# A change to a kernel

A Trainium2 kernel in raw Bass. Each change is traced through the code before it is run; then its result is given, and at the end why.

## The inputs

From the reference program:

~~~python
kernel_name = 'mk_gnn_resnorm_d2_gnn_r8_40231f'
_drawn_inputs = setup_inputs
def setup_inputs(seed: int=0):
    np.random.seed(seed)
    _w = jnp.asarray
    def _rec_inputs():
        import jax
        import jax.numpy as jnp
        _gk = jax.random.key(seed)
        x = -0.000202 + 1 * jax.random.normal(jax.random.fold_in(_gk, 1), (12500, 128), jnp.float32)
        src = jax.random.randint(jax.random.fold_in(_gk, 2), (200000,), 0, 12500, jnp.int32)
        dst = jax.random.randint(jax.random.fold_in(_gk, 3), (200000,), 0, 12500, jnp.int32)
        _o = jnp.argsort(dst, stable=True)
        src = src[_o]
        dst = dst[_o]
        edge_attr_128 = -8.16379e-05 + 0.999858 * jax.random.normal(jax.random.fold_in(_gk, 11), (200000, 128), jnp.float32)
        return (x, src, dst, edge_attr_128)
    x, src, dst, edge_attr_128 = _rec_inputs()
    def _L0_gnn_setup():
        import jax, jax.numpy as jnp
        import numpy as np
        N_NODES = 6250
        N_EDGES = 100000
        DIM = 128
        key = jax.random.key(seed)
        k1, k2, k3, k4, k5, k6 = jax.random.split(key, 6)
        node_emb = jax.random.normal(k1, (N_NODES, DIM), dtype=jnp.float32)
        edge_emb = jax.random.normal(k2, (N_EDGES, DIM), dtype=jnp.float32)
        W_att_w = jax.random.normal(k3, (2 * DIM,), dtype=jnp.float32) * 0.05
        W_att_b = jax.random.normal(k4, (1,), dtype=jnp.float32) * 0.05
        src = jax.random.randint(k5, (N_EDGES,), 0, N_NODES, dtype=jnp.int32)
        off = jax.random.randint(k6, (N_EDGES,), 1, N_NODES, dtype=jnp.int32)
        dst = (src + off) % N_NODES
        edge_list = jnp.stack([src, dst], axis=1)
        return {'node_emb': node_emb, 'edge_emb': edge_emb, 'W_att_w': W_att_w, 'W_att_b': W_att_b, 'edge_list': edge_list}
    _L0_gnn_all = _L0_gnn_setup()
    _L0_gnn_in = {k: v for k, v in _L0_gnn_all.items() if k in ('W_att_w', 'W_att_b')}
    del _L0_gnn_all
    def _L1_gnn_setup():
        import jax, jax.numpy as jnp
        import numpy as np
        N = 12500
        E = 200000
        IN = 128
        OUT = 128
        key = jax.random.key(seed)
        k1, k2, k3 = jax.random.split(key, 3)
        node_feature = jax.random.normal(k1, (N, IN), dtype=jnp.float32)
        edge_index = jax.random.randint(k2, (2, E), 0, N, dtype=jnp.int64)
        W = jax.random.normal(k3, (IN, OUT), dtype=jnp.float32) * (1.0 / np.sqrt(IN))
        b = jnp.zeros((OUT,), dtype=jnp.float32)
        return {'node_feature': node_feature, 'edge_index': edge_index, 'W': W, 'b': b}
    _L1_gnn_all = _L1_gnn_setup()
    _L1_gnn_in = {k: v for k, v in _L1_gnn_all.items() if k in ('W', 'b')}
    del _L1_gnn_all
    return {'x': x, 'src': src, 'dst': dst, 'edge_attr_128': edge_attr_128, 'L0_gnn_W_att_w': _L0_gnn_in['W_att_w'], 'L0_gnn_W_att_b': _L0_gnn_in['W_att_b'], 'L1_gnn_W': _L1_gnn_in['W'], 'L1_gnn_b': _L1_gnn_in['b']}
def setup_inputs(seed=0):
    import zlib
    import numpy as np
    out = dict(_drawn_inputs(seed))
    spreads = {'L1_gnn_b': (0.0, 0.1)}
    factors = {}
    for name, (base, spread) in spreads.items():
        noise = np.random.default_rng([zlib.crc32(name.encode()), seed]).standard_normal(out[name].shape)
        drawn = base * np.exp(spread * noise) if base else spread * noise
        out[name] = jnp.asarray(drawn.astype(out[name].dtype))
    for name, factor in factors.items():
        out[name] = (out[name] * factor).astype(out[name].dtype)
    return out
~~~

## The kernel

This version passes the check below. Parts that the changes do not touch are left out, as marked.

~~~python
import concourse.bass as bass
from concourse import mybir
from contextlib import ExitStack
F32, BF16, I32 = mybir.dt.float32, mybir.dt.bfloat16, mybir.dt.int32
ALU = mybir.AluOpType
ACT = mybir.ActivationFunctionType
AX = mybir.AxisListType
P = 128
N, E, D = 12500, 200000, 128
NB = -(-N // P)
LAST_NODES = N - (NB - 1) * P
T = 4
GE = P * T
G = -(-E // GE)
E_PAD = G * GE
AGAIN = E_PAD - E
# ... lines 17 to 30 stand in the diff
Q = -(-G // R)
# ... lines 32 to 38 stand in the diff
        def sb(name, shape, dt=F32):
            return ctx.enter_context(nc.sbuf_tensor(name, shape, dt))
# ... lines 41 to 44 left out
        ds = bass.ds
        SIDES = ("src", "dst")
        BEFORE = {"dst": 0, "src": S}
        given = {"src": src, "dst": dst, "edges": edge_attr}
        ordered = {"src": dram("ordered_src", (E, 1), I32), "dst": dram("ordered_dst", (E, 1), I32),
                   "edges": dram("ordered_edges", (E, D))}
        by_source = dram("rows_by_source", (E_PAD, ROW))
        notes = dram("notes_by_target", (E_PAD, 2))
        messages = dram("messages", (E_PAD, D))
        sums = {k: dram(f"sums_{k}", (S, P, ROW)) for k in ("src", "dst", "msg")}
        table = dram("projected_nodes", ((NB + 1) * P, D))
# ... lines 56 to 61 stand in the diff
        lower = sb("lower", [P, P], BF16)
        rest = sb("rest", [P, P], BF16)
# ... lines 64 to 69 stand in the diff
        nodes = sb("nodes", [P, NB, D])
        w_node = sb("w_node", [P, D])
        w_edge = sb("w_edge", [P, D])
# ... lines 73 to 94 left out
        first_node = {k: sb(f"first_node_{k}", [P, S]) for k in SIDES}
        keep = {k: sb(f"keep_{k}", [P, S]) for k in SIDES}
        drop = {k: sb(f"drop_{k}", [P, S]) for k in SIDES}
# ... lines 98 to 101 left out
        s_step = {k: sb(f"s_step_{k}", [P, S]) for k in SIDES}
        dinv = sb("dinv", [P, NB])
        deal = sb("deal", [P, U, T, ROW])
        prod = sb("prod", [P, T, D])
        picked = sb("picked", [P, 2, NB, T])
        posf = sb("posf", [P, 2, T])
        pos = sb("pos", [P, U, T], I32)
# ... lines 109 to 126 stand in the diff
        wgt = sb("wgt", [P, 2, GE])
        acc = sb("acc", [P, 3, ROW])
        both = sb("both", [P, 2, CH, ROW])
        part = {k: both[:, w, :, :] for w, k in enumerate(SIDES)}
        apart = both[:, :, :, :].rearrange("p w b f -> p (w b f)")[:, 0:OC]
# ... lines 132 to 141 stand in the diff
            if name not in sems:
                sems[name] = ctx.enter_context(nc.semaphore(name))
            return sems[name]
        def pair(view, n, k):
            return view.unsqueeze(1).to_broadcast([view.shape[0], n, k])
        def spread(view, n, k):
            return view.unsqueeze(2).to_broadcast([view.shape[0], n, k])
        def turns(i, off, m):
            return i * (U // m) + off // m
        def loaded(walk, i, off):
            steps = (S - 1 - off % U) // U + 1
            before, each = {"dst": (0, 2), "src": (2, 1), "msg": (3, 2)}[walk]
            return (turns(i, off, U) + 1) * (16 * each) + 16 * before * steps
        def rows_of(view):
            return view.rearrange("a p f -> (a p) f")
        class Chain:
            def __init__(self, eng, name, base=0):
                self.eng, self.sem, self.n = eng, sm(name), base
            def __call__(self, ins):
                self.n = self.n + 1
                ins.then_inc(self.sem, 1)
                self.eng.wait_ge(self.sem, self.n)
# ... lines 164 to 173 left out
        def _(sp):
# ... lines 175 to 196 left out
                    sp.sem_inc(sm("waited"), 1)
# ... lines 198 to 224 left out
                    sp.sem_inc(sm("waited"), 1)
                of_edges(make)
            def load_by_target(i, off):
                k, n = off % U, i * U + off
                if off >= U:
                    sp.wait_ge(sm("dst_summed"), n - (U - 1))
                    sp.wait_ge(sm("dst_scores_ready"), n - (U - 1))
                    sp.sem_inc(sm("waited"), 1)
                g = sp.value_load(group_i["dst"][0:1, ds(n, 1)], min_val=0, max_val=G - 1)
                row = sp.value_load(row_i[0:1, ds(n, 1)], min_val=0, max_val=E - GE)
                def make(a):
                    sp.dma_start(ring[:, k, :, 0:D], a["edges"][ds(row, GE), :].rearrange("(p j) f -> p j f", j=T)).then_inc(sm(f"rows_in{k}"), 16)
                of_edges(make)
                sp.dma_start(ring_note[:, k, :, :].rearrange("p j f -> p (j f)"), rows_of(note_groups[ds(g, 1), :, :])).then_inc(sm(f"rows_in{k}"), 16)
            def store_sums(walk, i, off, width):
                n, r = i * U + off, off % 3
                sp.wait_ge(sm(f"{walk}_added"), n + 1)
# ... lines 242 to 262 stand in the diff
            notes_written(0, G - 2)
# ... lines 264 to 277 stand in the diff
            sp.wait_ge(sm("dst_summed"), S)
            def load_by_source(i, off):
# ... lines 280 to 282 left out
                g = sp.value_load(group_i["src"][0:1, ds(n, 1)], min_val=0, max_val=G - 1)
                sp.dma_start(ring[:, k, :, :].rearrange("p j f -> p (j f)"), rows_of(source_groups[ds(g, 1), :, :])).then_inc(sm(f"rows_in{k}"), 16)
# ... lines 285 to 320 left out
                    sp.sem_inc(sm("waited"), 1)
# ... lines 322 to 350 left out
            with sp.Fori(0, NCH - 1) as i:
                messages_in(i, 1)
                sp.wait_ge(sm("result_ready"), i + 1)
                sp.dma_start(out[0:(NCH - 1) * CH * P, :].rearrange("(b p) f -> p b f", p=P)[:, ds(i * CH, CH), :], agg[:, :, :]).then_inc(sm("result_out"), 16)
            sp.wait_ge(sm("result_ready"), NCH)
            b0 = (NCH - 1) * CH
            sp.dma_start(out[b0 * P:(NB - 1) * P, :].rearrange("(b p) f -> p b f", p=P), agg[:, 0:CH - 1, :]).then_inc(sm("result_out"), 16)
            sp.dma_start(out[(NB - 1) * P:N, :], agg[0:LAST_NODES, CH - 1, :]).then_inc(sm("result_out"), 16)
# ... lines 359 to 361 left out
        def _(pool):
            loose = dict(allow_small_or_imprecise_dtypes=True)
            pool.iota(iota_f[:, :], [[1, P]], base=0, channel_multiplier=0, **loose).then_inc(sm("iotas"), 1)
# ... lines 365 to 370 stand in the diff
            flag = pool.to_reg(pool.value_load(flag_i[0:1, 0:1], min_val=0, max_val=P))
            with pool.If_ne(flag, 0):
                with pool.Fori(0, OC) as c:
                    pool.wait_ge(sm("order_placed"), c + 1)
                    pool.wait_ge(sm("order_in"), c * 16 + 16)
                    pool.sem_inc(sm("waited"), 1)
                    place = bass.IndirectOffsetOnAxis(ap=pos[0:OP, 0, 0:1], axis=0)
                    for what, of in (("edges", prod[0:OP, 0, :]), ("dst", pos[0:OP, 0, 1:2]), ("src", pos[0:OP, 0, 2:3])):
                        pool.indirect_dma_start(out=ordered[what][:, :], out_offset=place, in_=of, in_offset=None).then_inc(sm(f"order_out_{what}"), 16)
# ... lines 380 to 383 left out
                pool.sem_inc(sm("waited"), 1)
# ... lines 385 to 393 left out
            def store(i, off):
                n, r = i * U + off, off % 3
                pool.wait_ge(sm("src_added"), n + 1)
                pool.dma_start(rows_of(sums["src"][ds(n, 1), :, :]), acc[:, r, :]).then_inc(sm(f"src_sums_out{r}"), 16)
            with pool.Fori(0, S // U) as i:
                for k in range(U):
# ... lines 400 to 406 stand in the diff
                pool.wait_ge(sm("var_ready"), it + 1)
                pool.tensor_tensor(small[:, 7, :], small[:, 6, :], half_n[:, :], ALU.pow).then_inc(sm("rstd_ready"), 1)
            pool.wait_ge(sm("table_out"), 16 * NCH)
            pool.wait_ge(sm("no_node_out"), 16)
            def gather(i, off):
                n, k = i * U + off, off % U
                if off >= U:
                    pool.wait_ge(sm(f"msg_out{k}"), turns(i, off, U) * 16)
                pool.wait_ge(sm("sources_ready"), n + 1)
                pool.sem_inc(sm("waited"), 1)
# ... lines 417 to 427 left out
            with pool.Fori(0, NCH) as it:
                pool.wait_ge(sm("var_ready"), it + (NCH + 1))
                pool.tensor_tensor(small[:, 7, :], small[:, 6, :], half_n[:, :], ALU.pow).then_inc(sm("rstd_ready"), 1)
        @block.scalar
        def _(act):
            def pick_places(i, off):
# ... lines 434 to 440 stand in the diff
                act.wait_ge(sm("scored"), n + 1)
                if off >= U:
                    act.wait_ge(sm(f"note_out{k}"), turns(i, off, U) * 16)
                cols = ds(n * T, T)
                act.activation(deal[:, k, :, SOURCE], ids["src"][:, cols], ACT.Copy).then_inc(sm("sources_in_rows"), 1)
                act.activation(note[:, k, :, 0], deal[:, k, :, SCORE], ACT.Copy)
                act.activation(note[:, k, :, 1], ids["dst"][:, cols], ACT.Copy).then_inc(sm("notes_made"), 1)
                act.wait_ge(sm("notes_made"), n + 1)
                act.dma_start(rows_of(note_groups[ds(n, 1), :, :]), note[:, k, :, :].rearrange("p j f -> p (j f)")).then_inc(sm(f"note_out{k}"), 16)
            def exps(walk, i, off):
                n, b, c = i * U + off, off % 2, off % U
# ... lines 452 to 459 stand in the diff
                act.wait_ge(sm(f"{walk}_turned_back"), n + 1)
                if off >= 2:
                    act.wait_ge(sm(f"{walk}_summed"), n - 1)
                act.activation(wgt[:, b, :], qbank[b][:, :], ACT.Copy).then_inc(sm(f"{walk}_weights_out"), 1)
            def walk_step(walk, i, off):
                exps(walk, i, off)
# ... lines 466 to 479 stand in the diff
                walk_step("dst", 0, s)
            with act.Fori(G // U - 1, S // U - 1) as i:
                for k in range(U, 2 * U):
                    walk_step("dst", i, k)
            for s in range(S // U * U, S):
                walk_step("dst", 0, s)
# ... lines 486 to 525 left out
        def _(pe):
# ... lines 527 to 538 left out
            for w, k in enumerate(SIDES):
                for q in range(Q):
                    for j in range(T):
                        ins = pe.transpose(bank[w * Q + q][:, j * R:(j + 1) * R],
# ... lines 543 to 558 left out
            for q in range(Q):
                ins = pe.matmul(bank[1][:, 0:NB], ones[0:R, 0:P], passed[:, q, :], start=q == 0, stop=q == Q - 1)
            ins.then_inc(sm("passed_summed"), 1)
            pe.wait_ge(sm("lasts_ready"), 1)
            for w, k in enumerate(SIDES):
                ins = pe.transpose(bank[2][0:NB, w * P:(w + 1) * P], last[k][:, :], ident[:, :])
# ... lines 565 to 568 left out
            for w, k in enumerate(SIDES):
                ins = pe.matmul(bank[4 + w][:, 0:S], ones[0:NB, 0:P], done[0:NB, w, :], start=True, stop=True)
            ins.then_inc(sm("steps_ready"), 1)
            pe.wait_ge(sm("step_blocks_ready"), 1)
            for w, k in enumerate(SIDES):
                ins = pe.matmul(bank[w][:, 0:S], s_nodeT[0:NB, :], done[0:NB, w, :], start=True, stop=True)
            ins.then_inc(sm("step_scores_ready"), 1)
# ... lines 576 to 580 left out
            def count_on(i, off):
                n, b = i * U + off, off % 2
                pe.wait_ge(sm("places_picked"), n + 1)
# ... lines 584 to 600 stand in the diff
                pe.wait_ge(sm(f"{walk}_weights_ready"), n + 1)
                if off >= 2:
                    pe.wait_ge(sm(f"{walk}_weights_out"), n - 1)
                for j in range(T):
                    ins = pe.transpose(qbank[b][:, j * P:(j + 1) * P], wT[:, b, j * P:(j + 1) * P], ident[:, :])
                ins.then_inc(sm(f"{walk}_turned_back"), 1)
            def sum_rows(walk, i, off):
                n, b = i * U + off, off % 2
                pe.wait_ge(sm(f"{walk}_weights_out"), n + 1)
# ... lines 610 to 635 stand in the diff
                walk_step("dst", 0, s)
            with pe.Fori(G // U - 1, S // U - 1) as i:
# ... lines 638 to 645 stand in the diff
            with pe.Fori(0, S // U - 1) as i:
# ... lines 647 to 654 stand in the diff
                    ins = pe.transpose(tbank[j // T][:, j % T * P:(j % T + 1) * P], sq[:, j, :], ident[:, :])
                ins.then_inc(sm("result_turned"), 1)
                pe.wait_ge(sm("result_copied"), it + 1)
                for j in range(CH):
                    ins = pe.matmul(qbank[j // T][:, j % T * P:(j % T + 1) * P], wT[:, j // T, j % T * P:(j % T + 1) * P], w_proj[:, :], start=True, stop=True)
                ins.then_inc(sm("projection_ready"), 1)
            def sum_messages(i, off):
                n, b = i * U + off, off % 2
                pe.wait_ge(sm("msg_hot"), n + 1)
# ... lines 664 to 670 stand in the diff
            with pe.Fori(0, (S - 2) // U) as i:
                for k in range(2, U + 2):
                    sum_messages(i, k)
        @block.vector
        def _(dve):
            c = Chain(dve, "setup")
# ... lines 677 to 681 left out
            dve.memset(nodes[P // 2:P, NB - 1, :], 0.0)
            dve.memset(agg[:, 0, :], 0.0).then_inc(sm("pads_set"), 1)
# ... lines 684 to 696 stand in the diff
            c(dve.tensor_tensor(lifted[:, :], below[:, :], lower[:, :], ALU.subtract))
            c(dve.tensor_scalar(first_of[:, :], iota_p[:, :], float(AGAIN_P), None, ALU.is_lt))
            c(dve.tensor_scalar(spare[:, :], spare[:, :], first_of[:, 0:1], None, ALU.mult))
            c(dve.tensor_scalar(first_of[:, :], iota_p[:, :], float(P), None, ALU.mult))
            dve.sem_inc(sm("constants_ready"), 1)
            dve.wait_ge(sm("check_in"), 64)
            c(dve.tensor_tensor(apart[:, 0:CHECK + TAIL_C], here[:, 0:CHECK + TAIL_C], there[:, 0:CHECK + TAIL_C], ALU.is_gt))
            dve.reduce_max(unsorted[:, :], apart[:, 0:CHECK + TAIL_C], AX.X).then_inc(sm("apart_ready"), 1)
            dve.wait_ge(sm("flag_summed"), 1)
            dve.tensor_copy(flag_i[0:1, 0:1], bank[0][0:1, 0:1]).then_inc(sm("flag_ready"), 1)
# ... lines 707 to 741 left out
            c(dve.tensor_scalar(ends_i[:, :], lying["dst"][:, :, GE - 1], LOG_P, None, ALU.arith_shift_right))
# ... lines 743 to 745 left out
            for w, k in enumerate(SIDES):
                for q in range(Q):
                    dve.wait_ge(sm("numbers_turned"), w * Q + q + 1)
                    ins = dve.tensor_copy(ids[k][:, q * R * T:(q + 1) * R * T].rearrange("p (g j) -> p j g", j=T),
# ... lines 750 to 755 left out
            c(dve.tensor_copy(here[:, 0:width], ids["src"][:, :]))
# ... lines 757 to 787 left out
            c(dve.tensor_copy(last["src"][:, :], cum_i[:, :]))
            dve.wait_ge(sm("passed_summed"), 1)
            c(dve.tensor_copy(last["dst"][:, :], bank[1][:, 0:NB]))
# ... lines 791 to 795 left out
            for w, k in enumerate(SIDES):
                c(dve.tensor_copy(last_col[k][0:NB, :], bank[2][0:NB, w * P:w * P + 1]))
                ins = dve.tensor_scalar(done[0:NB, w, :], iota_s[0:NB, :], last_col[k][0:NB, 0:1], None, ALU.is_gt)
# ... lines 799 to 802 left out
            for w, k in enumerate(SIDES):
# ... lines 804 to 810 left out
                dve.sem_inc(sm("tables_ready"), 1)
                ins = dve.tensor_scalar(done[0:NB, w, :], first_node[k][0:NB, :], first_of[0:NB, 0:1], None, ALU.is_equal)
            ins.then_inc(sm("step_blocks_ready"), 1)
            dve.wait_ge(sm("step_scores_ready"), 1)
            for w, k in enumerate(SIDES):
                c(dve.tensor_copy(s_step[k][:, :], bank[w][:, 0:S]))
            dve.sem_inc(sm("step_scores_out"), 1)
# ... lines 818 to 826 stand in the diff
                if off >= U:
                    dve.wait_ge(sm(f"dealt{k}"), turns(i, off, U) * (16 * T))
                dve.reduce_sum(posf[:, b, :], picked[:, b, :, :].rearrange("p b j -> p j b"), AX.X).then_inc(sm("place_summed"), 1)
                dve.wait_ge(sm("place_summed"), n + 1)
                if final:
# ... lines 832 to 906 stand in the diff
                walk_step("dst", 0, s)
            with dve.Fori(G // U - 1, S // U - 1) as i:
# ... lines 909 to 917 stand in the diff
                walk_step("src", 0, s)
            with dve.Fori(0, S // U - 1) as i:
# ... lines 920 to 938 stand in the diff
                    c(dve.tensor_tensor(part[k][:, :, :], part[k][:, :, :], spread(scale2[:, w, :], CH, ROW), ALU.mult))
                c(dve.tensor_tensor(part["src"][:, :, :], part["src"][:, :, :], part["dst"][:, :, :], ALU.add))
                weight = part["src"][:, :, ONE]
                dve.wait_ge(sm("dinv_ready"), it + 1)
                dve.tensor_scalar(dinv[:, chunk], small[:, 0, :], 1.0, None, ALU.mult)
                c(dve.scalar_tensor_tensor(small[:, 1, :], weight, 0.0, weight, ALU.is_equal, ALU.add))
                c(dve.reciprocal(small[:, 2, :], small[:, 1, :]))
# ... lines 946 to 948 left out
                c(dve.tensor_tensor(agg[:, :, :], part["src"][:, :, 0:D], spread(small[:, 2, :], CH, D), ALU.mult))
# ... lines 950 to 968 left out
                dve.tensor_tensor(agg[:, T:CH, :], qbank[1][:, 0:(CH - T) * P].rearrange("p (j f) -> p j f", f=D),
                                  spread(dinv[:, ds(it * CH + T, CH - T)], CH - T, D), ALU.mult).then_inc(sm("projected"), 1)
            first_nodes(0, 0)
            with dve.Fori(0, NCH - 1) as i:
                first_nodes(i, 1)
            def hot_targets(i, off):
                n, b, k = i * U + off, off % 2, off % U
                dve.wait_ge(sm(f"rows_in{k}"), loaded("msg", i, off))
                dve.tensor_scalar(local[:, b, :], ring_note[:, k, :, 1], first_node["dst"][:, ds(n, 1)], None, ALU.subtract).then_inc(sm("msg_local"), 1)
# ... lines 978 to 984 stand in the diff
                if off >= 3:
                    dve.wait_ge(sm(f"msg_sums_out{r}"), turns(i, off, 3) * 16)
                if off >= 1:
                    dve.wait_ge(sm("msg_added"), n)
                dve.scalar_tensor_tensor(acc[:, r, 0:D], acc[:, (off - 1) % 3, 0:D], keep["dst"][:, ds(n, 1)], obank[b][:, 0:D], ALU.mult, ALU.add).then_inc(sm("msg_added"), 1)
# ... lines 990 to 1010 left out
                c(dve.tensor_tensor(sq[:, :, :], part["src"][:, :, 0:D], part["dst"][:, :, 0:D], ALU.add))
# ... lines 1012 to 1044 left out
~~~

## The check

Each version is built for the chip and then run in the instruction-level simulator with its race detector on. The run must end, and the outputs must be finite and agree with the reference within bounds. A version can fail by a data race, a semaphore race, a deadlock, NaN or inf, wrong values, a read of memory that it has not written, or a refusal by the build. The simulator fills memory that was never written with NaN and refuses most reads of bytes that still belong to an earlier tile.

## Change 1, to the kernel above

~~~diff
--- before.py
+++ after.py
@@ -17,14 +17,15 @@
 AGAIN_P = AGAIN // T
 S = G + NB - 1
 ROW = D + 4
-SCORE, SOURCE, TARGET, ONE = D, D + 1, D + 2, D + 3
+ONE, SCORE, SOURCE = D, D + 1, D + 2
+LEAST, DEGREE = D + 1, D + 2
 NO_NODE = NB * P
 BIG = 1e30
 FLOOR = -1e20
 SLOPE, EPS = 0.2, 1e-5
 LIFT = 2.0 ** 20
 U = 6
-LAG = 3
+LAG = 5
 CH = 7
 NCH = NB // CH
 R = 98
@@ -32,7 +33,7 @@
 OP, OC = 125, 1600
 LOG_P, LOG_GE = P.bit_length() - 1, GE.bit_length() - 1
 assert AGAIN_P * T == AGAIN and NB % CH == 0 and OP * OC == E and E < LIFT and NB < R + 1
-assert (S - 2) % U == 0 and U % 2 == 0 and U % 3 == 0 and (G - U) % U == 1 and (S - G + 1) % U == 2
+assert (S - 2) % U == 0 and U % 2 == 0 and U % 3 == 0 and (G - 2 * U) % U == 1 and (S - G + 1) % U == 2
 def resnorm_gnn_kernel(nc, x, src, dst, edge_attr, att_w, att_b, w1, b1, out):
     ctx = ExitStack()
     with ctx:
@@ -56,6 +57,7 @@
         iota_f = sb("iota_f", [P, P])
         iota_p = sb("iota_p", [P, 1])
         iota_s = sb("iota_s", [P, S])
+        iota_n = sb("iota_n", [P, P, T], BF16)
         iota_b = sb("iota_b", [P, NB, T], BF16)
         ident = sb("ident", [P, P])
         lifted = sb("lifted", [P, P], BF16)
@@ -64,6 +66,7 @@
         below = sb("below", [P, P])
         ones = sb("ones", [P, 512])
         onesb = sb("onesb", [P, P], BF16)
+        counts = sb("counts", [P, 2], BF16)
         half_n = sb("half_n", [P, CH])
         minus_lift = sb("minus_lift", [P, 1])
         spare = sb("spare", [P, T])
@@ -109,18 +112,19 @@
         note = sb("note", [P, U, T, 2])
         ring = sb("ring", [P, U, T, ROW])
         ring_note = sb("ring_note", [P, U, T, 2])
-        local = sb("local", [P, 2, T])
-        away = sb("away", [P, 2, T, P], BF16)
-        masked = sb("masked", [P, 2, T, P])
+        local = sb("local", [P, 2, T], BF16)
+        away = sb("away", [P, U, P, T], BF16)
+        masked = sb("masked", [P, 2, P, T])
+        hot_rows = masked[:, :, :, :].rearrange("p b n j -> p b (n j)").rearrange("p b (j n) -> p b j n", j=T)
         mx = sb("mx", [P, U])
         top = sb("top", [P, U])
         zneg = sb("zneg", [P, U])
-        state = sb("state", [P, U, 2])
+        ztop = sb("ztop", [P, U])
+        least = sb("least", [P, U])
         bias_hi = sb("bias_hi", [P, U])
         bias_lo = sb("bias_lo", [P, U])
         shift = sb("shift", [P, U])
         corr = sb("corr", [P, U])
-        members = sb("members", [P, U])
         exp_hi = sb("exp_hi", [P, 2, GE])
         exp_lo = sb("exp_lo", [P, 2, GE])
         wT = sb("wT", [P, 2, GE])
@@ -132,10 +136,10 @@
         small = sb("small", [P, 8, CH])
         scale2 = sb("scale2", [P, 2, CH])
         agg = sb("agg", [P, CH, D])
-        sq = sb("sq", [P, CH, D])
+        sq = exp_lo[:, :, :].rearrange("p b e -> p (b e)")[:, 0:CH * D].rearrange("p (b f) -> p b f", f=D)
         bank = [pb(f"bank{i}", [P, 512]) for i in range(8)]
-        tbank, qbank, obank = bank[0:2], bank[2:4], bank[4:6]
-        dbank, placebank = bank[6], bank[7]
+        tbank, qbank, obank = (bank[0], bank[1], bank[6]), bank[2:4], bank[4:6]
+        placebank = bank[7]
         places = placebank[:, 0:NB * T]
         sems = {}
         def sm(name):
@@ -242,21 +246,23 @@
                 sp.dma_start(rows_of(sums[walk][ds(n, 1), :, 0:width]), acc[:, r, 0:width]).then_inc(sm(f"{walk}_sums_out{r}"), 16)
             def notes_written(i, off):
                 sp.wait_ge(sm(f"note_out{off % U}"), (turns(i, off, U) + 1) * 16)
+                if off >= U:
+                    sp.sem_inc(sm("waited"), 1)
             def merged(i, off):
                 if not isinstance(i, int) or off + 2 < G:
                     edges(i, off + 2)
                 if off >= 2:
                     notes_written(i, off - 2)
                     load_by_target(i, off - 2)
-                if off >= U:
-                    store_sums("dst", i, off - U, ROW)
+                if off >= LAG + 3:
+                    store_sums("dst", i, off - (LAG + 3), ROW)
             sp.wait_ge(sm("tables_ready"), 2)
             edges(0, 0)
             edges(0, 1)
-            for n in range(U):
+            for n in range(2 * U):
                 merged(0, n)
-            with sp.Fori(0, (G - U) // U - 1) as i:
-                for k in range(U, 2 * U):
+            with sp.Fori(0, (G - 2 * U) // U - 1) as i:
+                for k in range(2 * U, 3 * U):
                     merged(i, k)
             for n in range(G - 1 - U, G):
                 merged(0, n)
@@ -264,14 +270,14 @@
             notes_written(0, G - 1)
             def rest_step(i, off):
                 load_by_target(i, off)
-                store_sums("dst", i, off - (U - 2), ROW)
+                store_sums("dst", i, off - (LAG + 1), ROW)
             rest_step(0, G - 2)
             with sp.Fori(G // U - 1, S // U - 1) as i:
                 for k in range(U, 2 * U):
                     rest_step(i, k)
             for s in range(S // U * U, S):
                 rest_step(0, s)
-            for s in range(S - (U - 2), S):
+            for s in range(S - (LAG + 1), S):
                 store_sums("dst", 0, s, ROW)
             for k in range(U):
                 sp.wait_ge(sm(f"dealt{k}"), ((G - 1 - k) // U + 1) * (16 * T))
@@ -365,6 +371,7 @@
             pool.iota(iota_p[:, :], [[0, 1]], base=0, channel_multiplier=1, **loose).then_inc(sm("iotas"), 1)
             pool.iota(iota_s[:, :], [[1, S]], base=0, channel_multiplier=0, **loose).then_inc(sm("iotas"), 1)
             pool.iota(iota_b[:, :, :], [[1, NB], [0, T]], base=0, channel_multiplier=0, **loose).then_inc(sm("iotas"), 1)
+            pool.iota(iota_n[:, :, :], [[1, P], [0, T]], base=0, channel_multiplier=0, **loose).then_inc(sm("iotas"), 1)
             pool.iota(spare[:, :], [[1, T]], base=E, channel_multiplier=T, **loose).then_inc(sm("iotas"), 1)
             pool.memset(half_n[:, :], -0.5).then_inc(sm("iotas"), 1)
             pool.wait_ge(sm("flag_ready"), 1)
@@ -400,7 +407,7 @@
                     store(i, k)
             for s in range(S // U * U, S):
                 store(0, s)
-            pool.wait_ge(sm("iotas"), 6)
+            pool.wait_ge(sm("iotas"), 7)
             with pool.Fori(0, NCH) as it:
                 pool.wait_ge(sm("deg_ready"), it + 1)
                 pool.tensor_tensor(small[:, 0, :], small[:, 3, :], half_n[:, :], ALU.pow).then_inc(sm("dinv_ready"), 1)
@@ -434,7 +441,7 @@
                 n, b = i * U + off, off % 2
                 act.wait_ge(sm("places_lifted"), n + 1)
                 if off >= 2:
-                    act.wait_ge(sm("placed"), n - 1)
+                    act.wait_ge(sm("place_summed"), n - 1)
                 act.activation(picked[:, b, :, :].rearrange("p b j -> p (b j)"), places, ACT.Relu, bias=minus_lift[:, 0:1]).then_inc(sm("places_picked"), 1)
             def make_notes(i, off):
                 n, k = i * U + off, off % U
@@ -452,8 +459,8 @@
                 act.wait_ge(sm(f"{walk}_bias_ready"), n + 1)
                 if off >= 2:
                     act.wait_ge(sm(f"{walk}_weights_ready"), n - 1)
-                act.activation(exp_hi[:, b, :], tbank[b][:, :], ACT.Exp, bias=bias_hi[:, c:c + 1])
-                act.activation(exp_lo[:, b, :], tbank[b][:, :], ACT.Exp, bias=bias_lo[:, c:c + 1], scale=SLOPE)
+                act.activation(exp_hi[:, b, :], tbank[off % 3][:, :], ACT.Exp, bias=bias_hi[:, c:c + 1])
+                act.activation(exp_lo[:, b, :], tbank[off % 3][:, :], ACT.Exp, bias=bias_lo[:, c:c + 1], scale=SLOPE)
                 act.activation(corr[:, c:c + 1], shift[:, c:c + 1], ACT.Exp).then_inc(sm(f"{walk}_exps_ready"), 1)
             def copy_weights(walk, i, off):
                 n, b = i * U + off, off % 2
@@ -466,14 +473,14 @@
                 if off >= 1:
                     copy_weights(walk, i, off - 1)
             def merged(i, off):
-                pick_places(i, off)
-                make_notes(i, off)
                 if off >= LAG:
                     walk_step("dst", i, off - LAG)
-            for n in range(U):
+                make_notes(i, off)
+                pick_places(i, off)
+            for n in range(2 * U):
                 merged(0, n)
-            with act.Fori(0, (G - U) // U) as i:
-                for k in range(U, 2 * U):
+            with act.Fori(0, (G - 2 * U) // U) as i:
+                for k in range(2 * U, 3 * U):
                     merged(i, k)
             merged(0, G - 1)
             for s in range(G - LAG, G - 1):
@@ -584,17 +591,12 @@
                 pe.matmul(places, rest[:, :], flat[:, b, :], start=False, stop=False, skip_group_check=True)
                 pe.matmul(places, lower[:, :], flat[:, b, :], start=False, stop=True, skip_group_check=True).then_inc(sm("hot_used"), 1)
             def turn(walk, i, off):
-                n, b = i * U + off, off % 2
+                n, b, c = i * U + off, off % 2, off % 3
                 pe.wait_ge(sm(f"{walk}_scores_ready"), n + 1)
-                if off >= 2:
-                    pe.wait_ge(sm(f"{walk}_exps_ready"), n - 1)
-                    if walk == "dst":
-                        pe.wait_ge(sm("dst_members"), n - 1)
-                if walk == "dst":
-                    for j in range(T):
-                        pe.matmul(dbank[:, b:b + 1], away[:, b, j, :], onesb[:, 0:1], start=j == 0, stop=j == T - 1)
+                if off >= 3:
+                    pe.wait_ge(sm(f"{walk}_exps_ready"), n - 2)
                 for j in range(T):
-                    ins = pe.transpose(tbank[b][:, j * P:(j + 1) * P], masked[:, b, j, :], ident[:, :])
+                    ins = pe.transpose(tbank[c][:, j * P:(j + 1) * P], masked[:, b, :, j], ident[:, :])
                 ins.then_inc(sm(f"{walk}_turned"), 1)
             def turn_back(walk, i, off):
                 n, b = i * U + off, off % 2
@@ -610,26 +612,38 @@
                 if off >= 2:
                     pe.wait_ge(sm(f"{walk}_added"), n - 1)
                 for j in range(T):
-                    ins = pe.matmul(obank[b][:, 0:ROW], wgt[:, b, j * P:(j + 1) * P], ring[:, off % U, j, :], start=j == 0, stop=j == T - 1)
+                    ins = pe.matmul(obank[b][:, 0:D + 1], wgt[:, b, j * P:(j + 1) * P], ring[:, off % U, j, 0:D + 1], start=j == 0, stop=j == T - 1)
+                if walk == "dst":
+                    degree = obank[b][:, DEGREE:DEGREE + 1]
+                    pe.matmul(degree, onesb[:, :], counts[:, 1:2], start=True, stop=False)
+                    for j in range(T):
+                        ins = pe.matmul(degree, away[:, off % U, :, j], counts[:, 0:1], start=False, stop=j == T - 1)
                 ins.then_inc(sm(f"{walk}_summed"), 1)
             def walk_step(walk, i, off, more=True):
                 if isinstance(i, int) and off == 0:
                     turn(walk, i, 0)
+                    turn(walk, i, 1)
                 if more:
-                    turn(walk, i, off + 1)
-                turn_back(walk, i, off)
+                    turn(walk, i, off + 2)
                 if off >= 1:
-                    sum_rows(walk, i, off - 1)
+                    turn_back(walk, i, off - 1)
+                if off >= 2:
+                    sum_rows(walk, i, off - 2)
+            def walk_end(walk):
+                turn_back(walk, 0, S - 1)
+                sum_rows(walk, 0, S - 2)
+                sum_rows(walk, 0, S - 1)
             def merged(i, off):
+                if off >= 1:
+                    count_on(i, off - 1)
                 lift_places(i, off)
                 if off >= LAG:
                     walk_step("dst", i, off - LAG)
-                count_on(i, off)
             pe.wait_ge(sm("step_scores_out"), 1)
-            for n in range(U):
+            for n in range(2 * U):
                 merged(0, n)
-            with pe.Fori(0, (G - U) // U) as i:
-                for k in range(U, 2 * U):
+            with pe.Fori(0, (G - 2 * U) // U) as i:
+                for k in range(2 * U, 3 * U):
                     merged(i, k)
             merged(0, G - 1)
             for s in range(G - LAG, G - 1):
@@ -638,8 +652,8 @@
                 for k in range(U, 2 * U):
                     walk_step("dst", i, k)
             for s in range(S // U * U, S):
-                walk_step("dst", 0, s, s + 1 < S)
-            sum_rows("dst", 0, S - 1)
+                walk_step("dst", 0, s, s + 2 < S)
+            walk_end("dst")
             pe.wait_ge(sm("dst_added"), S)
             for s in range(U):
                 walk_step("src", 0, s)
@@ -647,8 +661,8 @@
                 for k in range(U, 2 * U):
                     walk_step("src", i, k)
             for s in range(S // U * U, S):
-                walk_step("src", 0, s, s + 1 < S)
-            sum_rows("src", 0, S - 1)
+                walk_step("src", 0, s, s + 2 < S)
+            walk_end("src")
             with pe.Fori(0, NCH) as it:
                 pe.wait_ge(sm("first_result_ready"), it + 1)
                 for j in range(CH):
@@ -664,7 +678,7 @@
                 if off >= 2:
                     pe.wait_ge(sm("msg_added"), n - 1)
                 for j in range(T):
-                    ins = pe.matmul(obank[b][:, 0:D], masked[:, b, j, :], ring[:, off % U, j, 0:D], start=j == 0, stop=j == T - 1)
+                    ins = pe.matmul(obank[b][:, 0:D], hot_rows[:, b, j, :], ring[:, off % U, j, 0:D], start=j == 0, stop=j == T - 1)
                 ins.then_inc(sm("msg_summed"), 1)
             sum_messages(0, 0)
             sum_messages(0, 1)
@@ -684,13 +698,15 @@
             dve.memset(deal[:, :, :, D:ROW], 1.0)
             dve.memset(ring[:, :, :, D:ROW], 1.0)
             dve.memset(onesb[:, :], 1.0)
+            dve.memset(counts[:, 0:1], -1.0)
+            dve.memset(counts[:, 1:2], float(T))
             dve.memset(minus_lift[:, :], -LIFT)
             dve.memset(acc[:, :, :], 0.0)
             dve.memset(top[:, :], 0.0)
-            dve.memset(state[:, :, :], 0.0)
+            dve.memset(least[:, :], 0.0)
             for k in SIDES:
                 dve.memset(keep[k][:, 0:1], 0.0)
-            dve.wait_ge(sm("iotas"), 6)
+            dve.wait_ge(sm("iotas"), 7)
             for m, op in ((ident, ALU.is_equal), (below, ALU.is_gt), (rest, ALU.is_le)):
                 dve.tensor_scalar(m[:, :], iota_f[:, :], iota_p[:, 0:1], None, op)
             c(dve.tensor_scalar(lower[:, :], iota_f[:, :], iota_p[:, 0:1], -LIFT, ALU.is_equal, ALU.mult))
@@ -818,9 +834,12 @@
             def score(i, off):
                 n, k = i * U + off, off % U
                 dve.wait_ge(sm(f"edges_in{k}"), (turns(i, off, U) + 1) * 16)
-                dve.tensor_tensor(prod[:, :, :], deal[:, k, :, 0:D], pair(w_edge[:, :], T, D), ALU.mult).then_inc(sm("products_ready"), 1)
-                dve.wait_ge(sm("products_ready"), n + 1)
-                dve.reduce_sum(deal[:, k, :, SCORE:SCORE + 1], prod[:, :, :], AX.X).then_inc(sm("scored"), 1)
+                if off >= 1:
+                    dve.wait_ge(sm("scored"), n)
+                for j in range(T):
+                    ins = dve.scalar_tensor_tensor(prod[:, j, :], deal[:, k, j, 0:D], 1.0, w_edge[:, :], ALU.mult, ALU.mult,
+                                                   accum_out=deal[:, k, j, SCORE:SCORE + 1])
+                ins.then_inc(sm("scored"), 1)
             def place(i, off, final=False):
                 n, b, k = i * U + off, off % 2, off % U
                 dve.wait_ge(sm("places_picked"), n + 1)
@@ -832,75 +851,108 @@
                     dve.tensor_tensor(pos[:, k, :], posf[:, b, :], spare[:, :], ALU.add).then_inc(sm("placed"), 1)
                 else:
                     dve.tensor_copy(pos[:, k, :], posf[:, b, :]).then_inc(sm("placed"), 1)
-            def scores(walk, i, off):
-                n, b, k = i * U + off, off % 2, off % U
-                m = n + BEFORE[walk]
-                if walk == "src":
-                    each, of = ring[:, k, :, SCORE], ring[:, k, :, SOURCE]
-                else:
-                    each, of = ring_note[:, k, :, 0], ring_note[:, k, :, 1]
-                dve.wait_ge(sm(f"rows_in{k}"), loaded(walk, i, off))
-                dve.tensor_scalar(local[:, b, :], of, first_node[walk][:, ds(n, 1)], None, ALU.subtract).then_inc(sm("walk_local"), 1)
-                if off >= 2:
-                    dve.wait_ge(sm(f"{walk}_turned"), n - 1)
-                dve.wait_ge(sm("walk_local"), m + 1)
-                dve.tensor_tensor(away[:, b, :, :], pair(iota_f[:, :], T, P), spread(local[:, b, :], T, P), ALU.not_equal).then_inc(sm("walk_away"), 1)
-                dve.wait_ge(sm("walk_away"), m + 1)
-                dve.scalar_tensor_tensor(masked[:, b, :, :], away[:, b, :, :], -BIG, spread(each, T, P), ALU.mult, ALU.add).then_inc(sm(f"{walk}_scores_ready"), 1)
-            def maxima(walk, i, off):
-                n, b, k, o = i * U + off, off % 2, off % U, (off - 1) % U
-                now = slice(k, k + 1)
-                dropped, node = drop[walk][:, ds(n, 1)], s_step[walk][:, ds(n, 1)]
-                negm, negm_old = state[:, k, 0:1], state[:, o, 0:1]
-                c = Chain(dve, "walk_maxima", (n + BEFORE[walk]) * 4)
-                dve.tensor_scalar(zneg[:, now], top[:, o:o + 1], dropped, None, ALU.add)
-                dve.wait_ge(sm(f"{walk}_turned"), n + 1)
-                c(dve.reduce_max(mx[:, now], tbank[b][:, :], AX.X))
-                c(dve.tensor_scalar(top[:, now], mx[:, now], FLOOR, zneg[:, now], ALU.max, ALU.max))
-                c(dve.tensor_scalar(zneg[:, now], top[:, now], node, -1.0, ALU.add, ALU.mult))
-                c(dve.scalar_tensor_tensor(negm, zneg[:, now], SLOPE, zneg[:, now], ALU.mult, ALU.min))
-                dve.tensor_tensor(bias_hi[:, now], node, negm, ALU.add)
-                dve.scalar_tensor_tensor(bias_lo[:, now], node, SLOPE, negm, ALU.mult, ALU.add)
-                dve.tensor_scalar(shift[:, now], negm, negm_old, dropped, ALU.subtract, ALU.min).then_inc(sm(f"{walk}_bias_ready"), 1)
-                if walk == "dst":
-                    dve.tensor_scalar(members[:, now], dbank[:, b:b + 1], -1.0, float(GE), ALU.mult, ALU.add).then_inc(sm("dst_members"), 1)
-                    dve.wait_ge(sm("dst_members"), n + 1)
-                    dve.scalar_tensor_tensor(state[:, k, 1:2], state[:, o, 1:2], keep[walk][:, ds(n, 1)], members[:, now], ALU.mult, ALU.add)
-            def weights(walk, i, off):
-                n, b = i * U + off, off % 2
-                dve.wait_ge(sm(f"{walk}_exps_ready"), n + 1)
-                if off >= 2:
-                    dve.wait_ge(sm(f"{walk}_turned_back"), n - 1)
-                dve.tensor_tensor(wT[:, b, :], exp_hi[:, b, :], exp_lo[:, b, :], ALU.max).then_inc(sm(f"{walk}_weights_ready"), 1)
-            def add(walk, i, off):
-                n, b, k, r = i * U + off, off % 2, off % U, off % 3
-                dve.wait_ge(sm(f"{walk}_summed"), n + 1)
+            class Step:
+                def __init__(self, walk, i, off):
+                    self.walk, self.i, self.off = walk, i, off
+                    self.n, self.m = i * U + off, i * U + off + BEFORE[walk]
+                    self.b, self.k, self.o = off % 2, off % U, (off - 1) % U
+                    self.now, self.old = slice(off % U, off % U + 1), slice((off - 1) % U, (off - 1) % U + 1)
+                def nodes_of_edges(self):
+                    walk, k = self.walk, self.k
+                    of = ring[:, k, :, SOURCE] if walk == "src" else ring_note[:, k, :, 1]
+                    dve.wait_ge(sm(f"rows_in{k}"), loaded(walk, self.i, self.off))
+                    dve.tensor_scalar(local[:, self.b, :], of, first_node[walk][:, ds(self.n, 1)], None, ALU.subtract).then_inc(sm("walk_local"), 1)
+                def whose(self):
+                    if self.off >= 2:
+                        dve.wait_ge(sm(f"{self.walk}_turned"), self.n - 1)
+                    if self.walk == "dst" and self.off >= U:
+                        dve.wait_ge(sm("dst_summed"), self.n - (U - 1))
+                    dve.wait_ge(sm("walk_local"), self.m + 1)
+                    dve.tensor_tensor(away[:, self.k, :, :], iota_n[:, :, :], pair(local[:, self.b, :], P, T), ALU.not_equal).then_inc(sm("walk_away"), 1)
+                def scores(self):
+                    each = ring[:, self.k, :, SCORE] if self.walk == "src" else ring_note[:, self.k, :, 0]
+                    dve.wait_ge(sm("walk_away"), self.m + 1)
+                    dve.scalar_tensor_tensor(masked[:, self.b, :, :], away[:, self.k, :, :], -BIG, pair(each, P, T), ALU.mult, ALU.add).then_inc(sm(f"{self.walk}_scores_ready"), 1)
+                def maxima(self):
+                    dve.wait_ge(sm(f"{self.walk}_turned"), self.n + 1)
+                    dve.tensor_scalar(ztop[:, self.now], top[:, self.old], drop[self.walk][:, ds(self.n, 1)], None, ALU.add)
+                    dve.reduce_max(mx[:, self.now], tbank[self.off % 3][:, :], AX.X).then_inc(sm("walk_max"), 1)
+                def tops(self):
+                    dve.wait_ge(sm("walk_max"), self.m + 1)
+                    dve.tensor_scalar(top[:, self.now], mx[:, self.now], FLOOR, ztop[:, self.now], ALU.max, ALU.max).then_inc(sm("walk_top"), 1)
+                def lift(self):
+                    dve.wait_ge(sm("walk_top"), self.m + 1)
+                    dve.tensor_scalar(zneg[:, self.now], top[:, self.now], s_step[self.walk][:, ds(self.n, 1)], -1.0, ALU.add, ALU.mult).then_inc(sm("walk_zneg"), 1)
+                def bend(self):
+                    dve.wait_ge(sm("walk_zneg"), self.m + 1)
+                    dve.scalar_tensor_tensor(least[:, self.now], zneg[:, self.now], SLOPE, zneg[:, self.now], ALU.mult, ALU.min).then_inc(sm("walk_least"), 1)
+                def biases(self):
+                    walk, k, now = self.walk, self.k, self.now
+                    node, neg = s_step[walk][:, ds(self.n, 1)], least[:, now]
+                    dve.wait_ge(sm("walk_least"), self.m + 1)
+                    dve.tensor_tensor(bias_hi[:, now], node, neg, ALU.add)
+                    dve.scalar_tensor_tensor(bias_lo[:, now], node, SLOPE, neg, ALU.mult, ALU.add)
+                    dve.tensor_scalar(shift[:, now], neg, least[:, self.old], drop[walk][:, ds(self.n, 1)], ALU.subtract, ALU.min).then_inc(sm(f"{walk}_bias_ready"), 1)
+                def weights(self):
+                    walk, n, b = self.walk, self.n, self.b
+                    dve.wait_ge(sm(f"{walk}_exps_ready"), n + 1)
+                    if self.off >= 2:
+                        dve.wait_ge(sm(f"{walk}_turned_back"), n - 1)
+                    dve.tensor_tensor(wT[:, b, :], exp_hi[:, b, :], exp_lo[:, b, :], ALU.max).then_inc(sm(f"{walk}_weights_ready"), 1)
+                def add(self):
+                    walk, n, r = self.walk, self.n, self.off % 3
+                    dve.wait_ge(sm(f"{walk}_summed"), n + 1)
+                    if self.off >= 3:
+                        dve.wait_ge(sm(f"{walk}_sums_out{r}"), turns(self.i, self.off, 3) * 16)
+                    if self.off >= 1:
+                        dve.wait_ge(sm(f"{walk}_added"), n)
+                    before = (self.off - 1) % 3
+                    dve.tensor_copy(acc[:, r, LEAST:LEAST + 1], least[:, self.now])
+                    if walk == "dst":
+                        dve.scalar_tensor_tensor(acc[:, r, DEGREE:DEGREE + 1], acc[:, before, DEGREE:DEGREE + 1], keep[walk][:, ds(n, 1)], obank[self.b][:, DEGREE:DEGREE + 1], ALU.mult, ALU.add)
+                    dve.scalar_tensor_tensor(acc[:, r, 0:D + 1], acc[:, before, 0:D + 1], corr[:, self.now], obank[self.b][:, 0:D + 1],
+                                             ALU.mult, ALU.add).then_inc(sm(f"{walk}_added"), 1)
+            def walk_step(walk, i, off, more=True):
+                now = Step(walk, i, off)
+                if isinstance(i, int) and off == 0:
+                    for s in range(2):
+                        first = Step(walk, i, s)
+                        first.nodes_of_edges()
+                        first.whose()
+                        first.scores()
+                later = Step(walk, i, off + 2)
+                now.maxima()
+                if more:
+                    later.nodes_of_edges()
+                now.tops()
+                if more:
+                    later.whose()
+                now.lift()
+                if more:
+                    later.scores()
+                now.bend()
+                if off >= 1:
+                    Step(walk, i, off - 1).weights()
+                now.biases()
                 if off >= 3:
-                    dve.wait_ge(sm(f"{walk}_sums_out{r}"), turns(i, off, 3) * 16)
-                if off >= 1:
-                    dve.wait_ge(sm(f"{walk}_added"), n)
-                dve.scalar_tensor_tensor(acc[:, r, :], acc[:, (off - 1) % 3, :], corr[:, k:k + 1], obank[b][:, 0:ROW], ALU.mult, ALU.add).then_inc(sm("walk_rescaled"), 1)
-                dve.wait_ge(sm("walk_rescaled"), n + BEFORE[walk] + 1)
-                dve.tensor_copy(acc[:, r, SCORE:SCORE + 2], state[:, k, :]).then_inc(sm(f"{walk}_added"), 1)
-            def walk_step(walk, i, off, more=True):
-                if isinstance(i, int) and off == 0:
-                    scores(walk, i, 0)
-                maxima(walk, i, off)
-                if more:
-                    scores(walk, i, off + 1)
-                weights(walk, i, off)
-                if off >= 2:
-                    add(walk, i, off - 2)
+                    Step(walk, i, off - 3).add()
+            def walk_end(walk):
+                Step(walk, 0, S - 1).weights()
+                for s in range(S - 3, S):
+                    Step(walk, 0, s).add()
             def merged(i, off, final=False):
                 hot_group(i, off, True)
                 score(i, off)
                 if off >= LAG:
                     walk_step("dst", i, off - LAG)
-                place(i, off, final)
-            for n in range(U):
+                if off >= 1:
+                    place(i, off - 1)
+                if final:
+                    place(i, off, True)
+            for n in range(2 * U):
                 merged(0, n)
-            with dve.Fori(0, (G - U) // U) as i:
-                for k in range(U, 2 * U):
+            with dve.Fori(0, (G - 2 * U) // U) as i:
+                for k in range(2 * U, 3 * U):
                     merged(i, k)
             merged(0, G - 1, True)
             for s in range(G - LAG, G - 1):
@@ -909,9 +961,8 @@
                 for k in range(U, 2 * U):
                     walk_step("dst", i, k)
             for s in range(S // U * U, S):
-                walk_step("dst", 0, s, s + 1 < S)
-            for s in range(S - 2, S):
-                add("dst", 0, s)
+                walk_step("dst", 0, s, s + 2 < S)
+            walk_end("dst")
             for r in range(3):
                 dve.wait_ge(sm(f"dst_sums_out{r}"), 16 * ((S - r + 2) // 3))
             for s in range(U):
@@ -920,19 +971,18 @@
                 for k in range(U, 2 * U):
                     walk_step("src", i, k)
             for s in range(S // U * U, S):
-                walk_step("src", 0, s, s + 1 < S)
-            for s in range(S - 2, S):
-                add("src", 0, s)
+                walk_step("src", 0, s, s + 2 < S)
+            walk_end("src")
             def first_nodes(i, off):
                 it = i + off
                 chunk = ds(it * CH, CH)
                 c = Chain(dve, "first_nodes", it * 15)
                 dve.wait_ge(sm("chunk_in"), it * (32 * CH) + 32 * CH)
-                c(dve.tensor_tensor(small[:, 0, :], part["src"][:, :, SCORE], part["dst"][:, :, SCORE], ALU.min))
+                c(dve.tensor_tensor(small[:, 0, :], part["src"][:, :, LEAST], part["dst"][:, :, LEAST], ALU.min))
                 for w, k in enumerate(SIDES):
-                    ins = dve.tensor_tensor(scale2[:, w, :], small[:, 0, :], part[k][:, :, SCORE], ALU.subtract)
+                    ins = dve.tensor_tensor(scale2[:, w, :], small[:, 0, :], part[k][:, :, LEAST], ALU.subtract)
                 ins.then_inc(sm("merge_ready"), 1)
-                c(dve.tensor_scalar(small[:, 3, :], part["dst"][:, :, SOURCE], 1.0, None, ALU.add))
+                c(dve.tensor_scalar(small[:, 3, :], part["dst"][:, :, DEGREE], 1.0, None, ALU.add))
                 dve.sem_inc(sm("deg_ready"), 1)
                 dve.wait_ge(sm("merge_exp"), it + 1)
                 for w, k in enumerate(SIDES):
@@ -978,7 +1028,7 @@
                 if off >= 2:
                     dve.wait_ge(sm("msg_summed"), n - 1)
                 dve.wait_ge(sm("msg_local"), n + 1)
-                dve.tensor_tensor(masked[:, b, :, :], pair(iota_f[:, :], T, P), spread(local[:, b, :], T, P), ALU.is_equal).then_inc(sm("msg_hot"), 1)
+                dve.tensor_tensor(hot_rows[:, b, :, :], pair(iota_f[:, :], T, P), spread(local[:, b, :], T, P), ALU.is_equal).then_inc(sm("msg_hot"), 1)
             def add_messages(i, off):
                 n, b, r = i * U + off, off % 2, off % 3
                 dve.wait_ge(sm("msg_summed"), n + 1)
~~~

### Trace

1. Hunks in diff order.
- Constants: row columns become ONE=128, SCORE=129, SOURCE=130, with LEAST=129 and DEGREE=130 in the sums. LAG goes 3→5.
- Buffers: `iota_n`, `counts`, `ztop` and `least` are new. `away` becomes [P,6,P,T] BF16, `local` BF16, `masked` [P,2,P,T], viewed again as `hot_rows`. `state` and `members` go. `sq` becomes a view of `exp_lo`.
- PSUM: `tbank` = banks 0, 1, 6; `dbank` goes.
- SP: loads stay at n-2, stores move to n-8, peel is 2U.
- Pool: one more iota, waits of 7.
- ACT: walk first, then notes, then pick; the pick waits on `place_summed`.
- PE: turn runs two steps ahead, turn_back one behind, sum two behind; degree is a matmul in `obank`; `count_on` runs one behind.
- DVE: `accum_out` scores, staggered `Step` pieces, `place` one behind.

2. Trip counts. NB=98, G=391, S=488, U=6. (391-12)%6=1, (488-391+1)%6=2 and 486%6=0, so the assert holds. ACT, PE and DVE run n=0..11, then 63 trips covering 12..389, then 390. SP runs 62 trips covering 12..383, then 384..390. `dst` steps: 0..385 inside merged, 386..389, the loop 64..79 with k=6..11 giving 390..485, then 486 and 487. SP stores reach 382 at n=390, `rest_step(0, 389)` stores 383, the loop stores 384 onward, and the last range is 482..487. Every step occurs once.

3. Do the engines deadlock in steady state? DVE merged(n) runs walk step n-5, needing rows n-3, which SP loads in its merged(n-1). That load waits `dst_summed` ≥ n-8, or sum n-9, made in PE merged(n-2). SP's store of n-9, ahead of that load only through earlier trips, needs adds that DVE made by merged(n-1). ACT merged(n) waits for bias n-5 and turned_back n-6. PE merged(n) reaches turn_back(n-6) after `count_on(n-1)`, whose pick is in ACT merged(n-1), and after turn(n-3), whose scores come earlier in DVE's step n-5. DVE issues `weights` n-6 before `biases` n-5, and it needs exps n-6 from ACT merged(n-1). Then `place(n-1)` needs pick(n-1), also from merged(n-1). No wait points forward. The waits inside `hot_group` and `lift_places` are partly left out; printed `hot_used` merely arrives one group later.

4. First and last walk trips. At step 0 DVE scores 0 and 1 before `maxima`; PE turns 0, 1 and then 2; DVE's step 0 makes scores 2, waiting `turned` ≥ 1. At 485 turn(487) is issued; 486 and 487 have `more` false. PE `walk_end` does turn_back(487), sums 486 and 487; DVE `walk_end` does weights(487) and adds 485..487. ACT's tail is left out, and its unchanged `walk_step` still lags copy by one.

5. Can `tbank` be overwritten early? Turn n writes bank n%3 and waits `exps_ready` ≥ n-2, so exps n-3 is done; exps follows `bias_ready`, which follows the `reduce_max`. The src walk begins behind `pe.wait_ge(sm("dst_added"), S)`. Bank 6 has no `dbank` user left in the printed code.

6. Can `away` be overwritten while the degree matmul reads it? Slot n%6 was used by n-6; `dve.wait_ge(sm("dst_summed"), self.n - (U - 1))` demands sums through n-6, and `dst_summed` is attached to the last degree matmul. For step s, whose(s+2) needs sum s-4, which PE makes in step s-2: reachable. `masked` is guarded by `turned` ≥ n-1 before `away`, earlier on the same queue. The src walk has no PE reader of `away`.

7. Does the degree group harm the sums? It shares `obank[b]` with columns 0..128. Its `start=True` clears bits across the bank, not data, as the Trainium skill's PSUM page states; the sum group has already stopped and receives no further matmul. Column 130 gets 128·4=512 minus the away count, thus members. Operands are BF16 on both sides. The next use waits `added` ≥ n-1, after both DVE reads, since the increment is on the later one.

8. Values. `local` in BF16: 0..127 are exact, and larger differences cannot round below 128. `masked[:, b, n, j]` with `pair(each, P, T)` aligns j; transposing `masked[:, b, :, j]` gives the old layout. `ring` column 128 is 1.0 from the memset in the dst walk, and from `deal`'s untouched column in the src walk. `keep["dst"]` starts at 0, so DEGREE restarts. In src rows DEGREE holds leftovers but the degree is taken only from `part["dst"]`; LEAST and DEGREE are read for it and for the scales before the rescale.

9. DVE read-after-write. `ztop` precedes `reduce_max`, on whose `walk_max` the reader waits; `top`, `zneg` and `least` each have a semaphore. `corr` in `add` is behind exps waited by `weights` in an earlier step, and its slot recurs only six later. `shift`, `bias_hi` and `bias_lo` slots recur after exps s-1 has been waited. `acc` keeps `sums_out` and `added` waits.

10. Does the pick lose a wait? `picked[b]`'s only reader is the reduce that increments `place_summed`; waiting n-1 covers place n-2. `posf[b]`: the copy of n-2 precedes the reduce of n-1, which is waited before the reduce of n, so the queue closes it. `SCORE` in `deal` is read by `make_notes` before the pick that `place` waits on, which also orders slot reuse.

11. `score`: four `scalar_tensor_tensor` with `accum_out` into one column each; `scored` ≥ n guards `prod`. The Trainium skill describes accumulator output as a second instruction after the main one; its reduction for this op, taken here as a sum, is not printed.

12. Initialisation and aliases. Iotas now number 7: f, p, s, b, n, spare, half_n, matching both waits. `counts` and `least` are set before later setup waits. `sq` occupies 896 of `exp_lo`'s 1024 elements; its printed uses come after the src sums are stored, hence after the last weights read. `hot_rows` first writes likewise come after all turns. Space grows by about 1.5 KiB: +4096+1024 for `away` and `iota_n`, -3584 for `sq`; the total cannot be formed from the printed lines.

13. Weighing. No failing step was found. The riskiest new access is the PE read of `away` beside DVE's rewriting of it, closed by the `dst_summed` wait in `whose`. Residual doubt rests on `accum_out` and left-out `hot_group` and ACT tail lines. The forecast is that the version will pass.

Verdict before the run: it passes the check (chance of passing: 77 in 100).

### Result

The version passed the check.

## Why change 1 passed

A near version failed with a data race:

~~~text
PsumBankConflict: PSUM bank conflict (core 0): DVE READ(bank4) and the earlier PE WRITE(bank4) both use PSUM bank 4, partitions 0-31, and nothing orders them: the earlier instruction is PE instruction #475 and engine DVE is only synchronized with PE instructions through #461.
Prior Instruction I-5190 :  PE Matmult out=[dt.float32@bank4_set+258:[[512, 128], [1, 1]]] in=[dt.bfloat16@counts_set:[[2, 128], [1, 1]], dt.bfloat16@away_set+3:[[1024, 128], [4, 128]]] start_tensor_calc=False stop_tensor_calc=True tile_size=(128, 128) tile_position=(0, 0) 
[cut]
~~~

From that version to this one (the hunks that bear on the fault; 4 others are left out):

~~~diff
--- before.py
+++ after.py
@@ -137,8 +137,7 @@
         scale2 = sb("scale2", [P, 2, CH])
         agg = sb("agg", [P, CH, D])
-        sq = sb("sq", [P, CH, D])
+        sq = exp_lo[:, :, :].rearrange("p b e -> p (b e)")[:, 0:CH * D].rearrange("p (b f) -> p b f", f=D)
         bank = [pb(f"bank{i}", [P, 512]) for i in range(8)]
         tbank, qbank, obank = (bank[0], bank[1], bank[6]), bank[2:4], bank[4:6]
-        dbank = obank[0][:, 256:259]
         placebank = bank[7]
         places = placebank[:, 0:NB * T]
@@ -597,10 +596,4 @@
                 if off >= 3:
                     pe.wait_ge(sm(f"{walk}_exps_ready"), n - 2)
-                    if walk == "dst":
-                        pe.wait_ge(sm("dst_members"), n - 2)
-                if walk == "dst":
-                    pe.matmul(dbank[:, c:c + 1], onesb[:, :], counts[:, 1:2], start=True, stop=False)
-                    for j in range(T):
-                        pe.matmul(dbank[:, c:c + 1], away[:, b, :, j], counts[:, 0:1], start=False, stop=j == T - 1)
                 for j in range(T):
                     ins = pe.transpose(tbank[c][:, j * P:(j + 1) * P], masked[:, b, :, j], ident[:, :])
@@ -621,4 +614,9 @@
                 for j in range(T):
                     ins = pe.matmul(obank[b][:, 0:D + 1], wgt[:, b, j * P:(j + 1) * P], ring[:, off % U, j, 0:D + 1], start=j == 0, stop=j == T - 1)
+                if walk == "dst":
+                    degree = obank[b][:, DEGREE:DEGREE + 1]
+                    pe.matmul(degree, onesb[:, :], counts[:, 1:2], start=True, stop=False)
+                    for j in range(T):
+                        ins = pe.matmul(degree, away[:, off % U, :, j], counts[:, 0:1], start=False, stop=j == T - 1)
                 ins.then_inc(sm(f"{walk}_summed"), 1)
             def walk_step(walk, i, off, more=True):
@@ -886,14 +886,12 @@
                 def bend(self):
                     dve.wait_ge(sm("walk_zneg"), self.m + 1)
-                    dve.scalar_tensor_tensor(state[:, self.k, 0:1], zneg[:, self.now], SLOPE, zneg[:, self.now], ALU.mult, ALU.min).then_inc(sm("walk_least"), 1)
+                    dve.scalar_tensor_tensor(least[:, self.now], zneg[:, self.now], SLOPE, zneg[:, self.now], ALU.mult, ALU.min).then_inc(sm("walk_least"), 1)
                 def biases(self):
                     walk, k, now = self.walk, self.k, self.now
-                    node, least = s_step[walk][:, ds(self.n, 1)], state[:, k, 0:1]
+                    node, neg = s_step[walk][:, ds(self.n, 1)], least[:, now]
                     dve.wait_ge(sm("walk_least"), self.m + 1)
-                    dve.tensor_tensor(bias_hi[:, now], node, least, ALU.add)
-                    dve.scalar_tensor_tensor(bias_lo[:, now], node, SLOPE, least, ALU.mult, ALU.add)
-                    dve.tensor_scalar(shift[:, now], least, state[:, self.o, 0:1], drop[walk][:, ds(self.n, 1)], ALU.subtract, ALU.min).then_inc(sm(f"{walk}_bias_ready"), 1)
-                    if walk == "dst":
-                        dve.scalar_tensor_tensor(state[:, k, 1:2], state[:, self.o, 1:2], keep[walk][:, ds(self.n, 1)], dbank[:, self.off % 3:self.off % 3 + 1], ALU.mult, ALU.add).then_inc(sm("dst_members"), 1)
+                    dve.tensor_tensor(bias_hi[:, now], node, neg, ALU.add)
+                    dve.scalar_tensor_tensor(bias_lo[:, now], node, SLOPE, neg, ALU.mult, ALU.add)
+                    dve.tensor_scalar(shift[:, now], neg, least[:, self.old], drop[walk][:, ds(self.n, 1)], ALU.subtract, ALU.min).then_inc(sm(f"{walk}_bias_ready"), 1)
                 def weights(self):
                     walk, n, b = self.walk, self.n, self.b
@@ -909,6 +907,9 @@
                     if self.off >= 1:
                         dve.wait_ge(sm(f"{walk}_added"), n)
-                    dve.tensor_copy(acc[:, r, LEAST:LEAST + 2], state[:, self.k, :])
-                    dve.scalar_tensor_tensor(acc[:, r, 0:D + 1], acc[:, (self.off - 1) % 3, 0:D + 1], corr[:, self.now], obank[self.b][:, 0:D + 1],
+                    before = (self.off - 1) % 3
+                    dve.tensor_copy(acc[:, r, LEAST:LEAST + 1], least[:, self.now])
+                    if walk == "dst":
+                        dve.scalar_tensor_tensor(acc[:, r, DEGREE:DEGREE + 1], acc[:, before, DEGREE:DEGREE + 1], keep[walk][:, ds(n, 1)], obank[self.b][:, DEGREE:DEGREE + 1], ALU.mult, ALU.add)
+                    dve.scalar_tensor_tensor(acc[:, r, 0:D + 1], acc[:, before, 0:D + 1], corr[:, self.now], obank[self.b][:, 0:D + 1],
                                              ALU.mult, ALU.add).then_inc(sm(f"{walk}_added"), 1)
             def walk_step(walk, i, off, more=True):
~~~

The degree column could most easily break the change, because it shares a PSUM bank with row sums that DVE reads. The version keeps it in the row sums' own handshake. `sum_rows` writes `obank[b][:, DEGREE:DEGREE + 1]` after `pe.wait_ge(sm(f"{walk}_added"), n - 1)`. `dst_summed` is raised by the last degree matmul, and `add` waits on it before reading either range. Its `dst_added` increment follows both reads.

The near version put `dbank = obank[0][:, 256:259]` in bank 4, which also holds the even steps' sums. It wrote the column in `turn`, two steps ahead, under waits on `dst_scores_ready` and, from the fourth step, `dst_exps_ready` and `dst_members`, with none on `dst_added`. The message names a matmul reading `counts` and `away`, writing `bank4_set+258`, so column 2 of that `dbank`. DVE was synchronized only through #461, and the write was #475. The DVE instruction is cut. Likely it is the `obank` read in `add` or the `dbank` read in `biases`: neither was ordered with a later `turn`'s write, even to another column.

The deciding rule, in the message and on the skill's PSUM page, is that PE and DVE must be ordered per bank and quadrant, not per address. The new group's `start=True` clears only bits, after the sum group has stopped. `away` has six slots guarded by `dst_summed`.

On a chip. No chip run of this version is shown, and a pass in the simulator leaves that open.

The trace in hindsight. Steps 6 and 7 decided it: the last degree matmul raises `dst_summed` (step 6), and the column is in the sums' bank, whose next use waits on `dst_added` (step 7). Step 13 ranked `away` as the riskiest access, but the near run broke on the degree column's bank.

Step 3 is false in "SP's store of n-9, ahead of that load": in SP's merged(n-1) the load of n-3 precedes the store of n-9, and the latest store ahead is n-10, whose add DVE makes in merged(n-2). The no-deadlock conclusion stands.

Steps 3 and 4 leaned on left-out lines, and step 11 took the accumulator's reduction as a sum. The pass settles these doubts for the simulator. The other counts hold: 63 and 62 trips, 7 iotas, 512 minus the away count, 896 of 1024 elements.

To carry over. When a small matmul result is moved into a bank that another group uses, check that each PE write there is ordered with every DVE read of that bank × quadrant, not only with reads of the same columns.
